# A change to a kernel

A Trainium2 kernel in raw Bass. Each change is traced through the code before it is run; then its result is given, and at the end why.

## The inputs

From the reference program:

~~~python
kernel_name = 'mk_adaln_d2_jaxref_r8_89b478'
~~~

The reference program's inputs, by name, type and shape:

~~~text
L0_attn_hidden_states: float32 [16, 256, 128]
L0_attn_Wq: float32 [128, 128]
L0_attn_bq: float32 [128]
L0_attn_Wk: float32 [128, 128]
L0_attn_bk: float32 [128]
L0_attn_Wv: float32 [128, 128]
L0_attn_bv: float32 [128]
L0_attn_Wo: float32 [128, 128]
L0_attn_bo: float32 [128]
L0_ffn_Wqkv: float32 [6, 128, 3072]
L0_ffn_q_scale: float32 [6, 64]
L0_ffn_k_scale: float32 [6, 64]
L0_ffn_Wo: float32 [6, 1024, 128]
L0_ffn_ln_g: float32 [6, 128]
L0_ffn_ln_b: float32 [6, 128]
L0_ffn_W1: float32 [6, 128, 682]
L0_ffn_b1: float32 [6, 682]
L0_ffn_W2: float32 [6, 341, 128]
L0_ffn_b2: float32 [6, 128]
L0_c: float32 [16, 128]
L0_wmod: float32 [128, 768]
L1_attn_in_proj_w: float32 [128, 512]
L1_attn_conv_w: float32 [256, 1, 4]
L1_attn_conv_b: float32 [256]
L1_attn_x_proj_w: float32 [256, 96]
L1_attn_dt_proj_w: float32 [64, 256]
L1_attn_dt_proj_b: float32 [256]
L1_attn_A_log: float32 [256, 16]
L1_attn_D_param: float32 [256]
L1_attn_out_proj_w: float32 [256, 128]
L1_ffn_W: float32 [128, 128]
L1_ffn_b: float32 [128]
L1_ffn_lora_down: float32 [4, 100]
L1_ffn_lora_up: float32 [50, 4]
L1_ffn_down_aux: float32 [100, 128]
L1_ffn_up_aux: float32 [128, 50]
L1_c: float32 [16, 128]
L1_wmod: float32 [128, 768]
~~~

## The kernel

This version passes the check below. Parts that the changes do not touch are left out, as marked.

~~~python
from contextlib import ExitStack
import numpy as np
import concourse.bass as bass
from concourse import mybir
F32 = mybir.dt.float32
BF16 = mybir.dt.bfloat16
F32R = mybir.dt.float32r
ALU = mybir.AluOpType
ACT = mybir.ActivationFunctionType
AX = mybir.AxisListType
P = 128
NB, NT = 16, 256
TT = NT // P
H0, D0 = 16, 8
HB, DB = 16, 64
INNER = HB * DB
WIN = 32
# ... lines 18 to 20 left out
NS, CH, RANK, TAPS = 16, 256, 64, 4
# ... lines 22 to 25 left out
KEYS = P + WIN
MASKED = -1e30
def wait(engine, semaphore, value):
    if isinstance(value, int) and value <= 0:
        return
    engine.wait_ge(semaphore, value)
# ... lines 32 to 34 left out
    def sb(self, name, shape, dtype=F32):
        return self.stack.enter_context(self.nc.sbuf_tensor(f"{self.stage}_{name}", shape, dtype))
    def sems(self, names):
        return [self.stack.enter_context(self.nc.semaphore(f"{self.stage}_{name}")) for name in names.split()]
# ... lines 39 to 75 left out
        for half in range(2):
# ... lines 77 to 177 left out
    def __init__(self, s, name, xn=None):
# ... lines 179 to 182 left out
        self.xn = s.sb(name + "_xn", [P, TT, P]) if xn is None else xn
        self.moment, self.var_ready, self.rstd_ready, self.normed = s.sems(
            " ".join(f"{name}_{x}" for x in ("moment", "var_ready", "rstd_ready", "normed")))
def layernorm_stats(nc, dve, ln, src, n):
    for tt in range(TT):
        last = nc.vector.bn_stats(ln.st[:, tt], src[:, tt])
# ... lines 189 to 191 left out
    for tt in range(TT):
        last = nc.vector.bn_aggr(ln.mv[:, tt], ln.st[:, tt])
# ... lines 194 to 196 left out
def layernorm_pool(nc, pool, ln, g, n):
    pool.wait_ge(ln.var_ready, n + 1)
    nc.gpsimd.tensor_tensor(ln.rstd[:], ln.var[:], g.neg_half[:, 0:TT], ALU.pow).then_inc(ln.rstd_ready, 1)
def layernorm_apply(nc, dve, ln, src, n):
    dve.wait_ge(ln.rstd_ready, n + 1)
    for tt in range(TT):
        last = nc.vector.tensor_scalar(ln.xn[:, tt], src[:, tt], ln.mv[:, tt, 0:1], ln.rstd[:, tt:tt + 1], ALU.subtract, ALU.mult)
# ... lines 204 to 208 left out
QM_PIECES = 4
class StepA:
    def __init__(self, n, odd, front, heads, tail, last):
        self.n, self.odd, self.front, self.heads, self.tail, self.last = n, odd, front, heads, tail, last
# ... lines 213 to 222 left out
def phase_a(nc, g, d, ps):
    with ExitStack() as stack:
# ... lines 225 to 230 left out
        s.Pr = s.sb("Pr", [P, 4, TT, NT]); s.PT = s.sb("PT", [P, 4, TT, NT])
# ... lines 232 to 236 left out
        s.s_done, s.max_done, s.exp_done, s.t_done, s.pt_act, s.pt_dve, s.pv_done, s.rinv_ready = s.sems(
            "s_done max_done exp_done t_done pt_act pt_dve pv_done rinv_ready")
# ... lines 239 to 242 left out
        S_BANK, T_BANK, O_BANK, FRONT_BANK, TAIL_BANK = (0, 1), (2, 3), (4, 5), 6, 7
# ... lines 244 to 266 left out
        def _(dve):
            def body(step):
                n, f, t, u = step.n, step.n + 1, step.n - 1, step.n - 2
                pf = 1 - step.odd
# ... lines 271 to 326 left out
        def _(pool):
            def body(step):
                n, f, t = step.n, step.n + 1, step.n - 1
                pf = 1 - step.odd
                if step.front:
                    layernorm_pool(nc, pool, s.l1, g, f)
                    heads = H0 // QM_PIECES
# ... lines 334 to 345 left out
        def _(act):
            def body(step):
                n, f, t, u = step.n, step.n + 1, step.n - 1, step.n - 2
                pf = 1 - step.odd
# ... lines 350 to 384 left out
        def _(pe):
            def body(step):
                n, f, t, u = step.n, step.n + 1, step.n - 1, step.n - 2
                pf, pa = 1 - step.odd, step.odd
                for slot in range(SLOTS):
# ... lines 390 to 447 left out
                    if k is not None:
                        wait_pt(pe, item, k)
                        if k == 0:
                            pe.wait_ge(s.v_ready, item + 1)
                            wait(pe, s.o_ready, item - 1)
# ... lines 453 to 459 left out
                        last.then_inc(s.pv_done, 1)
            phase_a_steps(pe, body)
ITEMS = DEPTH * NB
WCHUNKS = 6
RAW = 3
# ... lines 465 to 489 stand in the diff
        if attn and slot in LATE_SLOT:
            uses.append(("tr", LATE_SLOT[slot]))
        if front and slot in TRANSPOSE_SLOT:
# ... lines 493 to 496 left out
class Step:
    def __init__(self, n, odd, front, tail, ffn, half=None, convert=False):
        self.n, self.odd, self.front, self.tail, self.ffn, self.convert = n, odd, front, tail, ffn, convert
# ... lines 500 to 504 left out
        else:
            self.attn = True
            self.uses = self.uses_before = spare_uses(True, True, True, True)
            start = sum(len(spare_uses(*stages_of(i))) for i in range(-1, 2))
            self.halves, self.first = every * half, start + (every if odd else 0) - 2 * every
# ... lines 510 to 515 stand in the diff
def phase_b_steps(engine, body):
    def whole(n):
        stages = stages_of(n)
        items = [divmod(n + d, NB) if there else None for d, there in zip((1, 0, -1, -2), stages)]
        body(Step(n, n % 2, items[0], items[2], items[3], convert=n == -1))
    def inner(l):
        with engine.Fori(1, NB // 2 - 1) as pair:
            n, half = NB * l + 2 * pair + 1, NB // 2 * l + pair
# ... lines 524 to 527 left out
    with engine.Fori(0, DEPTH - 1) as l:
        inner(l)
        n, half = NB * l + NB - 1, NB // 2 * l + NB // 2 - 1
# ... lines 531 to 537 left out
def phase_b(nc, g, d, ps):
    with ExitStack() as stack:
        s = Store(nc, stack, "b")
        s.Wraw = s.sb("Wraw", [P, RAW, 512])
        s.Whi = s.sb("Whi", [P, 3 * INNER], F32R); s.Wlo = s.sb("Wlo", [P, 3 * INNER], F32R)
        s.Wo = s.sb("Wo", [P, INNER // P, P]); s.W1 = s.sb("W1", [P, 2 * FF]); s.W2 = s.sb("W2", [P, 3, P])
# ... lines 544 to 552 stand in the diff
        s.rrep = s.sb("rrep", [P, TT, 4, DB]); s.rb = s.sb("rb", [P, 2, NT]); s.oT = s.sb("oT", [P, HPAIRS, NT])
        s.lp = s.sb("lp", [P, 7]); s.lnp = s.sb("lnp", [P, 2])
        s.xs2 = s.sb("xs2", [P, NT]); s.xtok = s.sb("xtok", [P, TT, P]); s.xnT = s.sb("xnT", [P, NT])
        s.ha = s.sb("ha", [P, 3, NT]); s.hgate = s.sb("hgate", [P, 3, NT])
        s.ff = LayerNorm(s, "ff", s.xtok)
        s.zeroed, s.wo_in, s.w1_in, s.w2_in, s.whi_done, s.w_ready = s.sems("zeroed wo_in w1_in w2_in whi_done w_ready")
        s.xhi_done, s.xs_ready, s.proj_done, s.act_front, s.dve_uv, s.dve_red, s.pool_add = s.sems(
            "xhi_done xs_ready proj_done act_front dve_uv dve_red pool_add")
        s.clamp_done, s.pool_r, s.s_done, s.max_done, s.exp_done, s.t_done, s.pt_ready, s.before_ready = s.sems(
            "clamp_done pool_r s_done max_done exp_done t_done pt_ready before_ready")
        s.pv_done, s.rinv_ready, s.rrep_ready, s.onorm, s.lp_ready, s.lnp_ready, s.shifted, s.gelu_done, s.hg_ready, s.x_ready = s.sems(
            "pv_done rinv_ready rrep_ready onorm lp_ready lnp_ready shifted gelu_done hg_ready x_ready")
        s.wqkv_in = s.sems(" ".join(f"wqkv_in_{i}" for i in range(RAW)))
        s.normed = s.sems("normed_0 normed_1")
        s.spare_full = s.sems("spare_full_0 spare_full_1")
        s.spare_free = s.sems("spare_free_0 spare_free_1")
        block = stack.enter_context(nc.Block())
        S_BANK, F_BANK, T_BANK, O_BANK, SPARE = (0, 1), (2, 3), 4, 5, (6, 7)
        OWN, BEFORE = slice(P + WIN, P + KEYS), slice(P, P + WIN)
        def pair_at(step, slot, lag):
            if (slot - lag) % 2:
                return None, None
            p = (slot - lag) // 2
# ... lines 576 to 587 stand in the diff
                for c in pieces:
                    wait(sp, s.w_ready, WCHUNKS * l + c + 1 - RAW)
                    sp.dma_start(s.Wraw[:, c % RAW], d["L0_ffn_Wqkv"][l, :, c * 512:(c + 1) * 512]).then_inc(s.wqkv_in[c % RAW], 16)
            for l in range(DEPTH):
                load_chunks(l, range(RAW if l == 0 else WCHUNKS))
                if l:
                    sp.wait_ge(s.shifted, NB * l)
                sp.dma_start(s.Wo[:], d["L0_ffn_Wo"][l].rearrange("(c p) n -> p c n", p=P)).then_inc(s.wo_in, 16)
# ... lines 596 to 610 left out
        def _(pe):
            def body(step):
                n, f, t, u = step.n, step.n + 1, step.n - 1, step.n - 2
                pf, pa = 1 - step.odd, step.odd
                def take_spare(use):
                    bank, uses = step.spare(use)
                    wait(pe, s.spare_free[bank], uses)
                    return ps[:, SPARE[bank]]
                def give_spare(use, last):
                    last.then_inc(s.spare_full[step.spare(use)[0]], 1)
                def read_out(bank_uses):
                    bank, uses = bank_uses
                    pe.wait_ge(s.spare_free[bank], uses + 1)
# ... lines 624 to 630 stand in the diff
                    give_spare(("tr", which), last)
                def values(slot):
                    item, p = pair_at(step, slot, PAIR_PV)
                    if p is None:
                        return
                    pe.wait_ge(s.pt_ready, HPAIRS * item + p + 1)
                    pe.wait_ge(s.before_ready, HPAIRS * item + p + 1)
                    if p == 0:
                        pe.wait_ge(s.act_front, len(PIECES) * (item + 1))
                    if p % 2 == 0:
                        wait(pe, s.onorm, GROUPS * item + p // 2)
# ... lines 642 to 662 stand in the diff
                        q, k = s.qkT[:, pa, p], s.qkT[:, pa, INNER // P + p]
                        for j in range(2):
                            side = slice(j * DB, (j + 1) * DB)
                            nc.tensor.matmul(ps[:, S_BANK[j], WIN:KEYS], q[side, 0:P], k[side, 0:P], start=False, stop=False, skip_group_check=True)
                        for j in range(2):
                            side = slice(j * DB, (j + 1) * DB)
# ... lines 669 to 674 stand in the diff
                        if slot == 0:
                            pe.wait_ge(s.xs_ready, f + 1)
                        if tt == 0:
                            pe.wait_ge(s.w_ready, WCHUNKS * step.front[0] + c + 1)
                        wait(pe, s.act_front, N * f + slot - 1)
                        if slot - 2 in QK:
                            pe.wait_ge(s.dve_uv, N_QK * f + QK.index(slot - 2) + 1)
                        rows, cols = slice(tt * P, (tt + 1) * P), slice(c * 512, (c + 1) * 512)
# ... lines 683 to 697 stand in the diff
                        pe.wait_ge(s.rrep_ready, GROUPS * item + i + 1)
                        for p in range(2):
                            for tt in range(TT):
                                last = nc.tensor.transpose(bank[:, p * NT + tt * P:p * NT + (tt + 1) * P],
                                                           s.rrep[:, tt, 2 * p:2 * p + 2].rearrange("p j e -> p (j e)"), g.ident[:])
# ... lines 703 to 715 stand in the diff
                            for tt in range(TT):
                                last = nc.tensor.transpose(bank[:, tt * P:(tt + 1) * P], s.xs2[:, tt * P:(tt + 1) * P], g.ident[:])
                            give_spare(("xt", 0), last)
                        if slot == XN_SLOT:
                            bank = take_spare(("xn", 0))
                            pe.wait_ge(s.ff.normed, t + 1)
# ... lines 722 to 724 left out
                    if step.ffn is not None:
# ... lines 726 to 737 left out
                        if slot == W2_SLOT:
                            bank = take_spare(("w2", 0))
                            pe.wait_ge(s.w2_in, 32 * lu + 32)
                            pe.wait_ge(s.hg_ready, u + 1)
# ... lines 742 to 748 stand in the diff
                        transpose_qk(f, TRANSPOSE_SLOT[slot])
            phase_b_steps(pe, body)
        @block.scalar
        def _(act):
            act.wait_ge(s.zeroed, 1)
            def body(step):
                n, f, t, u = step.n, step.n + 1, step.n - 1, step.n - 2
                pf, pa = 1 - step.odd, step.odd
                def full_spare(use):
                    bank, uses = step.spare(use)
                    act.wait_ge(s.spare_full[bank], uses + 1)
                    return bank
                def store_qk(parity, which):
                    tt, four = which
# ... lines 763 to 765 left out
                def exps(slot):
                    if not step.attn or slot % 2:
                        return
                    p = slot // 2
                    act.wait_ge(s.max_done, HPAIRS * n + p + 1)
                    wait(act, s.t_done, HPAIRS * n + p - 1)
                    wait(act, s.before_ready, HPAIRS * n + p - 1)
                    for j in range(2):
                        h = 2 * p + j
                        nc.scalar.activation(s.Pr[:, p % 2, j, 0:P], ps[:, S_BANK[j], WIN:KEYS], ACT.Exp,
                                             bias=s.nm[:, h, 0:1], accum_out=s.ssum[:, h, 0:1])
                        last = nc.scalar.activation(s.Pr[:, p % 2, j, P:], ps[:, S_BANK[j], KEYS:2 * KEYS], ACT.Exp,
                                                    bias=s.nm[:, h, 1:2], accum_out=s.ssum[:, h, 1:2])
                    last.then_inc(s.exp_done, 1)
                for slot in range(SLOTS):
                    if step.convert:
                        for c in ((0, 1) if slot == 0 else (slot + 1,) if slot < WCHUNKS - 1 else ()):
                            act.wait_ge(s.wqkv_in[c % RAW], 16 * (WCHUNKS // RAW) * step.front[0] + 16 * (c // RAW) + 16)
# ... lines 784 to 789 stand in the diff
                        if c < 4:
                            i = QK.index(slot)
                            wait(act, s.dve_red, N_QK * f + i - 1)
                            nc.scalar.activation(s.sq[:, i % 2], ps[:, F_BANK[slot % 2]], ACT.Square).then_inc(s.act_front, 1)
# ... lines 794 to 811 stand in the diff
                        nc.scalar.activation(s.rb[:], ps[:, SPARE[bank]].rearrange("p (a t) -> p a t", a=2), ACT.Copy).then_inc(s.spare_free[bank], 1)
                    if step.tail is not None:
                        if slot == XN_SLOT:
                            bank = full_spare(("xn", 0))
                            act.wait_ge(s.lnp_ready, t + 1)
                            nc.scalar.activation(s.xnT[:], ps[:, SPARE[bank], 0:NT], ACT.Identity, bias=s.lnp[:, 1:2],
                                                 scale=s.lnp[:, 0:1]).then_inc(s.spare_free[bank], 1)
                    if step.ffn is not None:
                        if slot in W1_SLOT:
# ... lines 821 to 825 left out
                            nc.scalar.activation(s.ha[0:width, c], ps[0:width, SPARE[bank], 0:NT], ACT.Identity,
                                                 bias=s.lp[0:width, 1 + c:2 + c]).then_inc(s.spare_free[bank], 1)
                        if slot == GELU_SLOT:
                            for c in range(3):
                                b, uses = step.spare(("w1", c))
                                act.wait_ge(s.spare_free[b], uses + 1)
# ... lines 832 to 834 left out
                    if step.front is not None and slot in TRANSPOSE_SLOT:
                        if slot == min(TRANSPOSE_SLOT):
                            wait(act, s.s_done, HPAIRS * (f - 1))
                        store_qk(pf, TRANSPOSE_SLOT[slot])
            phase_b_steps(act, body)
        @block.vector
# ... lines 841 to 848 stand in the diff
            lower, upper = slice(0, P // 2), slice(P // 2, P)
            def split_input(item, parity, src):
                dve.wait_ge(s.x_ready, item + 1)
                wait(dve, s.proj_done, len(PIECES) * (item - 1))
                own, shifted = g.xT[lower, bass.ds(src, NT)], g.xT[upper, bass.ds(src, NT - 1)]
                nc.vector.tensor_scalar_mul(s.xhi[lower, parity], own, 1.0)
                nc.vector.tensor_scalar_mul(s.xhi[upper, parity, 1:NT], shifted, 1.0).then_inc(s.xhi_done, 1)
                dve.wait_ge(s.xhi_done, item + 1)
                nc.vector.tensor_tensor(s.xlo[lower, parity], own, s.xhi[lower, parity].bitcast(F32), ALU.subtract)
                nc.vector.tensor_tensor(s.xlo[upper, parity, 1:NT], shifted, s.xhi[upper, parity, 1:NT].bitcast(F32), ALU.subtract).then_inc(s.xs_ready, 1)
            def body(step):
                n, f, t, u = step.n, step.n + 1, step.n - 1, step.n - 2
                def full_spare(use):
                    bank, uses = step.spare(use)
                    dve.wait_ge(s.spare_full[bank], uses + 1)
                    return bank
# ... lines 865 to 869 left out
                if step.tail is not None:
                    lt, dst = known(step.tail[0]), known(step.tail[1] * NT)
                    x_lower, x_upper, x_all = g.xT[lower, bass.ds(dst, NT)], g.xT[upper, bass.ds(dst, NT - 1)], g.xT[:, bass.ds(dst, NT)]
                if step.ffn is not None:
# ... lines 874 to 929 stand in the diff
                        sin = g.rotab[:, bass.ds(lf, 1), 2 * which + 1, tt]
                        nc.vector.tensor_tensor(s.w[:, tt, c * 512:(c + 1) * 512].rearrange("p (h e) -> p h e", e=DB),
                                                ps[:, F_BANK[slot % 2]].rearrange("p (h e) -> p h e", e=DB),
                                                g.rotab[:, bass.ds(lf, 1), 2 * which, tt].broadcast_to((P, 8, DB)), ALU.mult)
                        for z in range(2):
                            last = nc.vector.tensor_tensor(turned[:, :, z], raw[:, :, 1 - z],
                                                           sin[:, :, z * (DB // 2):(z + 1) * (DB // 2)].broadcast_to((P, 8, DB // 2)), ALU.mult)
# ... lines 937 to 952 stand in the diff
                            dve.wait_ge(s.spare_free[bank], step.spare(("xt", 0))[1] + 1)
                            layernorm_stats(nc, dve, s.ff, s.xtok, t)
# ... lines 955 to 967 stand in the diff
                        bank = full_spare(("w2", 0))
                        nc.vector.scalar_tensor_tensor(out=x_end, in0=ps[:, SPARE[bank], 0:NT], scalar=s.lp[:, 0:1], in1=x_end,
                                                       op0=ALU.add, op1=ALU.add).then_inc(s.spare_free[bank], 1)
                        dve.wait_ge(s.spare_free[bank], step.spare(("w2", 0))[1] + 1)
# ... lines 972 to 975 left out
        def _(pool):
            def body(step):
                f, t, u = step.n + 1, step.n - 1, step.n - 2
                for slot in range(SLOTS):
                    if step.front is not None and slot in QK:
                        tt, c = PIECES[slot]
                        i = QK.index(slot)
# ... lines 983 to 1004 stand in the diff
SCAN_SLOT = {5: 0, 9: 1}
C_SLOT = {8 + i: i for i in range(PAIRS)}
# ... lines 1007 to 1018 left out
        self.n, self.odd, self.inner, self.delta, self.states, self.tail, self.store = n, odd, inner, delta, states, tail, store
# ... lines 1020 to 1029 left out
def phase_c(nc, g, d, ps, out):
    with ExitStack() as stack:
# ... lines 1032 to 1049 left out
        s.zb_ready, s.abs_done, s.exp_done, s.sp_done, s.delta_ready, s.du_ready, s.dA_ready, s.b_full, s.c_full = s.sems(
            "zb_ready abs_done exp_done sp_done delta_ready du_ready dA_ready b_full c_full")
# ... lines 1052 to 1057 left out
        B_BANK, C_BANK, Y_BANK, F_BANK, G_BANK, TAIL_BANK = (0, 1), (2, 3), 4, 5, 6, 7
# ... lines 1059 to 1084 left out
        def _(dve):
# ... lines 1086 to 1093 left out
            def body(step):
# ... lines 1095 to 1105 left out
                for slot in range(SLOTS):
# ... lines 1107 to 1139 left out
                    if step.states and slot in SCAN_SLOT:
                        half = SCAN_SLOT[slot]
# ... lines 1142 to 1176 left out
        def _(pool):
            def body(step):
# ... lines 1179 to 1182 left out
                for slot in range(SLOTS):
# ... lines 1184 to 1186 left out
                    if step.states:
                        for j, is_c, i in copies(slot):
                            rows = s.rows[:, j % 2]
# ... lines 1190 to 1204 left out
        def _(act):
            act.wait_ge(s.zeroed, 1)
            act.sem_inc(s.stored, 16)
            def body(step):
# ... lines 1209 to 1212 left out
                for slot in range(SLOTS):
# ... lines 1214 to 1248 left out
                    if step.delta and slot in FACTOR_SLOT:
                        if slot == min(FACTOR_SLOT):
                            act.wait_ge(s.delta_ready, f + 1)
                        for j in range(*FACTOR_SLOT[slot]):
                            half, c, i = j // NS, j % NS // (NS // 2), j // NS * (NS // 2) + j % (NS // 2)
# ... lines 1254 to 1375 left out
        g.ident = g.sb("ident", [P, P]); g.neg_half = g.sb("neg_half", [P, 2 * HB])
# ... lines 1377 to 1380 left out
        ps = stack.enter_context(nc.psum_tensor("ps", [P, 8, 512], F32))
# ... lines 1382 to 1398 left out
    half = np.arange(0, DB, 2, dtype=np.float32)
# ... lines 1400 to 1427 left out
~~~

## The check

Each version is built for the chip and then run in the instruction-level simulator with its race detector on. The run must end, and the outputs must be finite and agree with the reference within bounds. A version can fail by a data race, a semaphore race, a deadlock, NaN or inf, wrong values, a read of memory that it has not written, or a refusal by the build. The simulator fills memory that was never written with NaN and refuses most reads of bytes that still belong to an earlier tile.

## Change 1, to the kernel above

~~~diff
--- before.py
+++ after.py
@@ -465,25 +465,24 @@
 PIECES = [(0, 0), (0, 1), (0, 2), (0, 3), (1, 0), (1, 1), (1, 2), (1, 3), (0, 4), (0, 5), (1, 4), (1, 5)]
 QK = [slot for slot, (_, c) in enumerate(PIECES) if c < 4]
 N_QK = len(QK)
-POWER_SLOT = {3: 0, 7: 1}
-POOL_NORM_SLOT, NORM_SLOT = {10: 1}, {7: 0}
-TRANSPOSE_SLOT = {8: (0, 0), 10: (0, 2), 11: (0, 1), 12: (0, 3), 13: (1, 0), 14: (1, 2)}
-LATE_SLOT = {1: (1, 1), 2: (1, 3)}
 HPAIRS = HB // 2
-PAIR_T, PAIR_PV, GROUP_O = 2, 3, 6
 GROUPS = HPAIRS // 2
-WO_SLOT, RES_SLOT, XT_SLOT, STATS_SLOT, NORMED_SLOT, XN_SLOT = 4, 5, 10, 11, 14, 15
-W1_SLOT = {3: 0, 5: 1, 7: 2}
-GELU_SLOT, GATE_SLOT, W2_SLOT, END_SLOT, SPLIT_SLOT = 8, 9, 15, 15, 12
+PAIR_T, PAIR_PV = 2, 4
+SPREAD_SLOT, TURN_SLOT, SCALE_SLOT = 4, 5, 7
+DVE_NORM_SLOT, POOL_NORM_SLOT = {5: 0, 7: 1}, 10
+TRANSPOSE_SLOT = {9: (0, 0), 10: (0, 2), 11: (0, 1), 13: (1, 0), 14: (1, 2)}
+LATE_SLOT = {1: (0, 3), 3: (1, 1), 6: (1, 3)}
+WO_SLOT, RES_SLOT, XT_SLOT, STATS_SLOT, NORMED_SLOT, XN_SLOT = (4, 5), 6, 8, 9, 11, 12
+W1_SLOT = {2: 0, 3: 1, 7: 2}
+GELU_SLOT, GATE_SLOT, W2_SLOT, END_SLOT, SPLIT_SLOT = 9, 11, 15, 15, 12
 def spare_uses(front, attn, tail, ffn):
     uses = []
     for slot in range(SLOTS):
-        if tail and slot == 0:
-            uses.append(("rb", GROUPS - 1))
-        if attn and slot and slot % 4 == 0:
-            uses.append(("rb", slot // 4 - 1))
+        group = (slot - TURN_SLOT) // 4
+        if slot % 4 == TURN_SLOT % 4 and (attn if group >= 0 else tail):
+            uses.append(("rb", group % GROUPS))
         if tail:
-            uses += [(kind, 0) for at, kind in ((WO_SLOT, "wo"), (XT_SLOT, "xt"), (XN_SLOT, "xn")) if slot == at]
+            uses += [(kind, 0) for at, kind in ((WO_SLOT[0], "wo"), (XT_SLOT, "xt"), (XN_SLOT, "xn")) if slot == at]
         if ffn:
             uses += [("w1", W1_SLOT[slot])] if slot in W1_SLOT else []
             uses += [("w2", 0)] if slot == W2_SLOT else []
@@ -510,6 +509,13 @@
     def spare(self, use):
         i = self.first + self.uses.index(use)
         return i % 2, self.halves + i // 2
+    def last_spares(self, uses):
+        last = {i % 2: i for i in sorted(self.first + self.uses.index(use) for use in uses)}
+        return [(bank, self.halves + i // 2) for bank, i in last.items()]
+    def last_spares_of_before(self, uses):
+        start = self.first - len(self.uses_before)
+        last = {i % 2: i for i in sorted(start + self.uses_before.index(use) for use in uses)}
+        return [(bank, self.halves + i // 2) for bank, i in last.items()]
     def spare_of_before(self, use):
         i = self.first - len(self.uses_before) + self.uses_before.index(use)
         return i % 2, self.halves + i // 2
@@ -544,9 +550,9 @@
         s.xhi = s.sb("xhi", [P, 2, NT], F32R); s.xlo = s.sb("xlo", [P, 2, NT], F32R)
         s.w = s.sb("w", [P, TT, 2 * INNER])
         s.vt = s.sb("vt", [P, 4, 512]); s.sq = s.sb("sq", [P, 2, 512])
-        s.ss = s.sb("ss", [P, TT, 2 * HB]); s.ssm = s.sb("ssm", [P, TT, 2 * HB]); s.rn = s.sb("rn", [P, TT, 2 * HB])
+        s.ss = s.sb("ss", [P, TT, 2 * HB]); s.ssm = s.sb("ssm", [P, TT, 2 * HB]); s.tiny = s.sb("tiny", [P, HB]); s.rn = s.sb("rn", [P, TT, 2 * HB])
         s.qkT = s.sb("qkT", [P, 2, 2 * INNER // P, NT])
-        s.V = s.sb("V", [P, 2, TT, HPAIRS, 3 * DB])
+        s.V = s.sb("V", [P, 2, TT, INNER])
         s.nm = s.sb("nm", [P, HB, TT]); s.ssum = s.sb("ssum", [P, HB, TT]); s.rinv = s.sb("rinv", [P, HB, TT])
         s.Pr = s.sb("Pr", [P, 2, 2, P + KEYS])
         s.PT = s.sb("PT", [P, 2, 2, 2 * KEYS])
@@ -576,12 +582,13 @@
             if p >= 0:
                 return (step.n, p) if step.attn else (None, None)
             return (step.n - 1, p + HPAIRS) if step.tail is not None else (None, None)
-        def group_at(step, slot):
-            if slot % 4:
+        def group_at(step, slot, lag):
+            if (slot - lag) % 4:
                 return None, None
-            if slot:
-                return (step.n, slot // 4 - 1) if step.attn else (None, None)
-            return (step.n - 1, GROUPS - 1) if step.tail is not None else (None, None)
+            i = (slot - lag) // 4
+            if i >= 0:
+                return (step.n, i) if step.attn else (None, None)
+            return (step.n - 1, i + GROUPS) if step.tail is not None else (None, None)
         @block.sync
         def _(sp):
             def load_chunks(l, pieces):
@@ -624,7 +631,7 @@
                 def transpose_qk(item, which):
                     tt, four = which
                     bank = take_spare(("tr", which))
-                    pe.wait_ge(s.normed[tt], item + 1)
+                    pe.wait_ge(s.normed[tt], 2 * item + four // 2 + 1)
                     for i in range(4):
                         c = four * 4 + i
                         last = nc.tensor.transpose(bank[:, i * P:(i + 1) * P], s.w[:, tt, c * P:(c + 1) * P], g.ident[:])
@@ -642,21 +649,23 @@
                     pt, v = s.PT[:, p % 2], s.V[:, pa if slot >= PAIR_PV else 1 - pa]
                     at = p % 2 * NT
                     for j in range(2):
-                        side = slice(j * DB, j * DB + P)
-                        nc.tensor.matmul(ps[:, O_BANK, at:at + KEYS], v[:, 0, p, side], pt[:, j, 0:KEYS], start=j == 0, stop=False,
+                        side, head = slice(j * DB, (j + 1) * DB), slice((2 * p + j) * DB, (2 * p + j + 1) * DB)
+                        nc.tensor.matmul(ps[side, O_BANK, at:at + KEYS], v[:, 0, head], pt[:, j, 0:KEYS], start=True, stop=False,
                                          skip_group_check=True)
-                        last = nc.tensor.matmul(ps[:, O_BANK, at + P:at + NT], v[:, 1, p, side], pt[:, j, KEYS:KEYS + P], start=False, stop=j == 1,
+                    for j in range(2):
+                        side, head = slice(j * DB, (j + 1) * DB), slice((2 * p + j) * DB, (2 * p + j + 1) * DB)
+                        last = nc.tensor.matmul(ps[side, O_BANK, at + P:at + NT], v[:, 1, head], pt[:, j, KEYS:KEYS + P], start=False, stop=True,
                                                 skip_group_check=True)
                     last.then_inc(s.pv_done, 1)
                 for slot in range(SLOTS):
                     if step.attn and slot % 2 == 0:
                         p = slot // 2
                         if p == 0:
-                            read_out(step.spare_of_before(("tr", (1, 0))))
-                            read_out(step.spare_of_before(("tr", (1, 2))))
+                            for bank_uses in step.last_spares_of_before([("tr", use) for use in TRANSPOSE_SLOT.values()]):
+                                read_out(bank_uses)
                         if p == HPAIRS // 2:
-                            read_out(step.spare(("tr", (1, 1))))
-                            read_out(step.spare(("tr", (1, 3))))
+                            for bank_uses in step.last_spares([("tr", use) for use in LATE_SLOT.values()]):
+                                read_out(bank_uses)
                         wait(pe, s.exp_done, HPAIRS * n + p)
                         for j in range(2):
                             nc.tensor.matmul(ps[:, S_BANK[j], 0:TT * KEYS], g.ident_bf[:], g.mask_bf[:], start=True, stop=False, skip_group_check=True)
@@ -669,6 +678,15 @@
                             last = nc.tensor.matmul(ps[:, S_BANK[j], KEYS:2 * KEYS], q[side, P:NT], k[side, P - WIN:NT], start=False, stop=True,
                                                     skip_group_check=True)
                         last.then_inc(s.s_done, 1)
+                    values(slot)
+                    item, p = pair_at(step, slot, PAIR_T)
+                    if p is not None:
+                        pe.wait_ge(s.exp_done, HPAIRS * item + p + 1)
+                        wait(pe, s.pt_ready, HPAIRS * item + p)
+                        for j in range(2):
+                            nc.tensor.transpose(ps[:, T_BANK, j * NT:j * NT + P], s.Pr[:, p % 2, j, 0:P], g.ident[:])
+                            last = nc.tensor.transpose(ps[:, T_BANK, j * NT + P:(j + 1) * NT], s.Pr[:, p % 2, j, OWN], g.ident[:])
+                        last.then_inc(s.t_done, 1)
                     if step.front is not None and slot < len(PIECES):
                         tt, c = PIECES[slot]
                         N = len(PIECES)
@@ -683,15 +701,7 @@
                         nc.tensor.matmul(ps[:, F_BANK[slot % 2]], s.xlo[:, pf, rows], s.Whi[:, cols], start=True, stop=False)
                         nc.tensor.matmul(ps[:, F_BANK[slot % 2]], s.xhi[:, pf, rows], s.Wlo[:, cols], start=False, stop=False)
                         nc.tensor.matmul(ps[:, F_BANK[slot % 2]], s.xhi[:, pf, rows], s.Whi[:, cols], start=False, stop=True).then_inc(s.proj_done, 1)
-                    item, p = pair_at(step, slot, PAIR_T)
-                    if p is not None:
-                        pe.wait_ge(s.exp_done, HPAIRS * item + p + 1)
-                        wait(pe, s.pt_ready, HPAIRS * item + p)
-                        for j in range(2):
-                            nc.tensor.transpose(ps[:, T_BANK, j * NT:j * NT + P], s.Pr[:, p % 2, j, 0:P], g.ident[:])
-                            last = nc.tensor.transpose(ps[:, T_BANK, j * NT + P:(j + 1) * NT], s.Pr[:, p % 2, j, OWN], g.ident[:])
-                        last.then_inc(s.t_done, 1)
-                    item, i = group_at(step, slot)
+                    item, i = group_at(step, slot, TURN_SLOT)
                     if i is not None:
                         use = ("rb", i)
                         bank = take_spare(use)
@@ -703,13 +713,16 @@
                         give_spare(use, last)
                     if step.tail is not None:
                         lt = step.tail[0]
-                        if slot == WO_SLOT:
-                            bank = take_spare(("wo", 0))
-                            pe.wait_ge(s.onorm, GROUPS * (t + 1))
-                            pe.wait_ge(s.wo_in, 16 * lt + 16)
-                            for c in range(INNER // P):
-                                last = nc.tensor.matmul(bank[:, 0:NT], s.Wo[:, c], s.oT[:, c], start=c == 0, stop=c == INNER // P - 1)
-                            give_spare(("wo", 0), last)
+                        if slot in WO_SLOT:
+                            half = WO_SLOT.index(slot)
+                            if half == 0:
+                                bank_wo = take_spare(("wo", 0))
+                                pe.wait_ge(s.wo_in, 16 * lt + 16)
+                            pe.wait_ge(s.onorm, GROUPS * t + 2 * half + 2)
+                            for c in range(half * 4, half * 4 + 4):
+                                last = nc.tensor.matmul(bank_wo[:, 0:NT], s.Wo[:, c], s.oT[:, c], start=c == 0, stop=c == INNER // P - 1)
+                            if half == 1:
+                                give_spare(("wo", 0), last)
                         if slot == XT_SLOT:
                             bank = take_spare(("xt", 0))
                             pe.wait_ge(s.shifted, t + 1)
@@ -742,7 +755,6 @@
                             for c, (_, width) in enumerate(FF_CHUNKS):
                                 last = nc.tensor.matmul(bank[:, 0:NT], s.W2[0:width, c], s.ha[0:width, c], start=c == 0, stop=c == 2)
                             give_spare(("w2", 0), last)
-                    values(slot)
                     if step.attn and slot in LATE_SLOT:
                         transpose_qk(n, LATE_SLOT[slot])
                     if step.front is not None and slot in TRANSPOSE_SLOT:
@@ -784,6 +796,13 @@
                             if c == 0:
                                 wait(act, s.proj_done, len(PIECES) * f)
                             nc.scalar.activation(s.Whi[:, c * 512:(c + 1) * 512], s.Wraw[:, c % RAW], ACT.Copy).then_inc(s.whi_done, 1)
+                    item, p = pair_at(step, slot, PAIR_T)
+                    if p is not None:
+                        act.wait_ge(s.t_done, HPAIRS * item + p + 1)
+                        wait(act, s.pv_done, HPAIRS * item + p - 1)
+                        nc.scalar.activation(s.PT[:, p % 2].rearrange("p j (k c) -> p j k c", k=TT)[:, :, :, 0:P],
+                                             ps[:, T_BANK].rearrange("p (j k c) -> p j k c", j=2, k=TT), ACT.Copy).then_inc(s.pt_ready, 1)
+                    exps(slot)
                     if step.front is not None and slot < len(PIECES):
                         tt, c = PIECES[slot]
                         act.wait_ge(s.proj_done, len(PIECES) * f + slot + 1)
@@ -794,18 +813,9 @@
                         else:
                             if (tt, c) == (0, 4):
                                 wait(act, s.pv_done, HPAIRS * (f - 1))
-                            pairs = slice((c - 4) * 4, (c - 3) * 4)
-                            nc.scalar.activation(s.V[:, pf, tt, pairs].rearrange("p a (r e) -> p a r e", e=DB)[:, :, 0:3:2],
-                                                 ps[:, F_BANK[slot % 2]].rearrange("p (a r e) -> p a r e", r=2, e=DB),
+                            nc.scalar.activation(s.V[:, pf, tt, (c - 4) * 512:(c - 3) * 512], ps[:, F_BANK[slot % 2]],
                                                  ACT.Copy).then_inc(s.act_front, 1)
-                    item, p = pair_at(step, slot, PAIR_T)
-                    if p is not None:
-                        act.wait_ge(s.t_done, HPAIRS * item + p + 1)
-                        wait(act, s.pv_done, HPAIRS * item + p - 1)
-                        nc.scalar.activation(s.PT[:, p % 2].rearrange("p j (k c) -> p j k c", k=TT)[:, :, :, 0:P],
-                                             ps[:, T_BANK].rearrange("p (j k c) -> p j k c", j=2, k=TT), ACT.Copy).then_inc(s.pt_ready, 1)
-                    exps(slot)
-                    item, i = group_at(step, slot)
+                    item, i = group_at(step, slot, TURN_SLOT)
                     if i is not None:
                         bank = full_spare(("rb", i))
                         wait(act, s.onorm, GROUPS * item + i)
@@ -841,8 +851,9 @@
         def _(dve):
             for buffer in (s.xhi, s.xlo):
                 nc.vector.memset(buffer[:].bitcast(F32), 0.0)
-            for buffer in (s.xs2, s.ha, s.V, s.PT):
+            for buffer in (s.xs2, s.ha, s.PT):
                 nc.vector.memset(buffer[:], 0.0)
+            nc.vector.memset(s.tiny[:], 1e-24)
             nc.vector.memset(s.hgate[:], 0.0).then_inc(s.zeroed, 1)
             dve.wait_ge(s.zeroed, 1)
             dve.sem_inc(s.x_ready, NB)
@@ -874,56 +885,64 @@
                     lu, end = known(step.ffn[0]), known(step.ffn[1] * NT)
                     x_end = g.xT[:, bass.ds(end, NT)]
                     nc.vector.tensor_scalar_mul(s.lp[:], g.lparam[:, bass.ds(lu, 1), 2:9].rearrange("p a k -> p (a k)"), 1.0).then_inc(s.lp_ready, 1)
-                def divide(slot):
-                    if step.attn and slot % 4 == 3:
-                        i = slot // 4
-                        heads = slice(4 * i, 4 * i + 4)
-                        dve.wait_ge(s.exp_done, HPAIRS * n + 2 * i + 2)
-                        nc.vector.reciprocal(s.rinv[:, heads], s.ssum[:, heads]).then_inc(s.rinv_ready, 1)
-                        if i:
-                            b, uses = step.spare(("rb", i - 1))
-                            dve.wait_ge(s.spare_full[b], uses + 1)
-                        elif step.tail is not None:
-                            b, uses = step.spare(("rb", GROUPS - 1))
-                            dve.wait_ge(s.spare_full[b], uses + 1)
-                        dve.wait_ge(s.rinv_ready, GROUPS * n + i + 1)
-                        nc.vector.tensor_copy(s.rrep[:], s.rinv[:, heads].rearrange("p h (t o) -> p t h o", o=1).broadcast_to((P, TT, 4, DB))).then_inc(s.rrep_ready, 1)
-                    if slot % 4 == GROUP_O % 4:
-                        i = (slot - GROUP_O) // 4
-                        item, i = (n, i) if i >= 0 else (n - 1, i + GROUPS)
-                        if step.attn if item is n else step.tail is not None:
-                            dve.wait_ge(s.pv_done, HPAIRS * item + 2 * i + 2)
-                            if i == 0 and step.tail is not None:
-                                full_spare(("wo", 0))
-                            b, uses = step.spare(("rb", i))
-                            dve.wait_ge(s.spare_free[b], uses + 1)
-                            nc.vector.tensor_tensor(s.oT[:, 2 * i:2 * i + 2], ps[:, O_BANK].rearrange("p (a t) -> p a t", a=2), s.rb[:],
-                                                    ALU.mult).then_inc(s.onorm, 1)
+                def spread_sums(slot):
+                    item, i = group_at(step, slot, SPREAD_SLOT)
+                    if i is None:
+                        return
+                    heads = slice(4 * i, 4 * i + 4)
+                    dve.wait_ge(s.exp_done, HPAIRS * item + 2 * i + 2)
+                    nc.vector.reciprocal(s.rinv[:, heads], s.ssum[:, heads]).then_inc(s.rinv_ready, 1)
+                    if slot >= TURN_SLOT:
+                        b, uses = step.spare(("rb", i - 1))
+                        dve.wait_ge(s.spare_full[b], uses + 1)
+                    elif slot == SPREAD_SLOT and step.tail is not None:
+                        b, uses = step.spare(("rb", GROUPS - 1))
+                        dve.wait_ge(s.spare_full[b], uses + 1)
+                    elif slot < SPREAD_SLOT:
+                        b, uses = step.spare_of_before(("rb", i - 1))
+                        dve.wait_ge(s.spare_full[b], uses + 1)
+                    dve.wait_ge(s.rinv_ready, GROUPS * item + i + 1)
+                    wide = s.rinv[:, heads].rearrange("p h (t o) -> p t h o", o=1).broadcast_to((P, TT, 4, DB))
+                    nc.vector.tensor_tensor(s.rrep[:], wide, wide, ALU.max).then_inc(s.rrep_ready, 1)
+                def scale_outputs(slot):
+                    item, i = group_at(step, slot, SCALE_SLOT)
+                    if i is None:
+                        return
+                    dve.wait_ge(s.pv_done, HPAIRS * item + 2 * i + 2)
+                    if i == 0 and step.tail is not None:
+                        full_spare(("wo", 0))
+                    b, uses = step.spare(("rb", i))
+                    dve.wait_ge(s.spare_free[b], uses + 1)
+                    nc.vector.tensor_tensor(s.oT[:, 2 * i:2 * i + 2], ps[:, O_BANK].rearrange("p (a t) -> p a t", a=2), s.rb[:],
+                                            ALU.mult).then_inc(s.onorm, 1)
                 for slot in range(SLOTS):
                     if step.convert:
                         for c in ((0, 1) if slot == 0 else (slot + 1,) if slot < WCHUNKS - 1 else ()):
                             cols = slice(c * 512, (c + 1) * 512)
                             dve.wait_ge(s.whi_done, WCHUNKS * lf + c + 1)
                             nc.vector.tensor_tensor(s.Wlo[:, cols], s.Wraw[:, c % RAW], s.Whi[:, cols].bitcast(F32), ALU.subtract).then_inc(s.w_ready, 1)
-                    divide(slot)
+                    scale_outputs(slot)
+                    item, p = pair_at(step, slot, PAIR_T)
+                    if p is not None:
+                        dve.wait_ge(s.exp_done, HPAIRS * item + p + 1)
+                        wait(dve, s.pv_done, HPAIRS * item + p - 1)
+                        nc.vector.transpose(s.PT[P - WIN:P, p % 2, :, P:KEYS], s.Pr[0:WIN, p % 2, :, BEFORE]).then_inc(s.before_ready, 1)
                     if step.attn and slot % 2 == 0:
                         p = slot // 2
                         dve.wait_ge(s.s_done, HPAIRS * n + p + 1)
                         nc.vector.tensor_reduce(s.nm[:, 2 * p:2 * p + 2], ps[:, S_BANK[0]:S_BANK[1] + 1, 0:TT * KEYS].rearrange("p j (t k) -> p j t k", t=TT),
                                                 AX.X, ALU.max, negate=True).then_inc(s.max_done, 1)
-                    item, p = pair_at(step, slot, PAIR_T)
-                    if p is not None:
-                        dve.wait_ge(s.exp_done, HPAIRS * item + p + 1)
-                        wait(dve, s.pv_done, HPAIRS * item + p - 1)
-                        nc.vector.transpose(s.PT[P - WIN:P, p % 2, :, P:KEYS], s.Pr[0:WIN, p % 2, :, BEFORE]).then_inc(s.before_ready, 1)
+                    spread_sums(slot)
                     if step.front is not None and slot in QK:
                         tt, c = PIECES[slot]
                         which, i = c // 2, QK.index(slot)
                         dve.wait_ge(s.act_front, len(PIECES) * f + slot + 1)
-                        if step.attn and c == 0:
-                            for use in ((0, 1), (0, 3)) if tt == 0 else ((1, 1), (1, 3)):
-                                b, uses = step.spare_of_before(("tr", use)) if tt == 0 else step.spare(("tr", use))
+                        if step.attn and (tt, c) == (0, 0):
+                            for b, uses in step.last_spares_of_before([("tr", use) for use in TRANSPOSE_SLOT.values()]):
                                 dve.wait_ge(s.spare_full[b], uses + 1)
+                        if step.attn and (tt, c) in ((0, 3), (1, 1), (1, 3)):
+                            b, uses = step.spare(("tr", (tt, c)))
+                            dve.wait_ge(s.spare_full[b], uses + 1)
                         wait(dve, s.pool_add, N_QK * f + i - 3)
                         raw = ps[:, F_BANK[slot % 2]].rearrange("p (h z e) -> p h z e", z=2, e=DB // 2)
                         turned = s.vt[:, i % 4].rearrange("p (h z e) -> p h z e", z=2, e=DB // 2)
@@ -937,16 +956,18 @@
                         last.then_inc(s.dve_uv, 1)
                         nc.vector.tensor_reduce(s.ss[:, tt, c * 8:(c + 1) * 8], s.sq[:, i % 2].rearrange("p (h e) -> p h e", e=DB),
                                                 AX.X, ALU.add).then_inc(s.dve_red, 1)
-                        if c == 3:
+                        if c % 2:
+                            heads = slice((c - 1) * 8, (c + 1) * 8)
                             dve.wait_ge(s.dve_red, N_QK * f + i + 1)
-                            nc.vector.tensor_scalar_max(s.ssm[:, tt], s.ss[:, tt], 1e-24).then_inc(s.clamp_done, 1)
+                            nc.vector.tensor_tensor(s.ssm[:, tt, heads], s.ss[:, tt, heads], s.tiny[:], ALU.max).then_inc(s.clamp_done, 1)
                     if step.tail is not None:
                         if slot == RES_SLOT:
                             bank = full_spare(("wo", 0))
+                            nc.vector.tensor_tensor(s.xs2[lower], ps[lower, SPARE[bank], 0:NT], x_lower, ALU.add)
+                            nc.vector.tensor_tensor(s.xs2[upper, 1:NT], ps[upper, SPARE[bank], 0:NT - 1], x_upper, ALU.add).then_inc(s.shifted, 1)
+                            dve.wait_ge(s.shifted, t + 1)
                             nc.vector.tensor_tensor(x_all, ps[:, SPARE[bank], 0:NT], x_all, ALU.add).then_inc(s.spare_free[bank], 1)
                             dve.wait_ge(s.spare_free[bank], step.spare(("wo", 0))[1] + 1)
-                            nc.vector.tensor_scalar_mul(s.xs2[lower], x_lower, 1.0)
-                            nc.vector.tensor_scalar_mul(s.xs2[upper, 1:NT], x_upper, 1.0).then_inc(s.shifted, 1)
                         if slot == STATS_SLOT:
                             bank = full_spare(("xt", 0))
                             nc.vector.tensor_copy(s.xtok[:], ps[:, SPARE[bank], 0:NT].rearrange("p (t e) -> p t e", t=TT)).then_inc(s.spare_free[bank], 1)
@@ -955,13 +976,13 @@
                         if slot == NORMED_SLOT:
                             layernorm_apply(nc, dve, s.ff, s.xtok, t)
                             nc.vector.tensor_scalar_mul(s.lnp[:], g.lparam[:, bass.ds(lt, 1), 0:2].rearrange("p a k -> p (a k)"), 1.0).then_inc(s.lnp_ready, 1)
-                    if step.front is not None and slot in NORM_SLOT:
-                        tt = NORM_SLOT[slot]
-                        dve.wait_ge(s.pool_r, TT * f + tt + 1)
-                        dve.wait_ge(s.pool_add, N_QK * f + 4 * tt + 4)
-                        rows = s.w[:, tt].rearrange("p (h e) -> p h e", e=DB)
-                        nc.vector.tensor_tensor(rows, rows, s.rn[:, tt].rearrange("p (h o) -> p h o", o=1).broadcast_to((P, 2 * HB, DB)),
-                                                ALU.mult).then_inc(s.normed[tt], 1)
+                    if step.front is not None and slot in DVE_NORM_SLOT:
+                        half = DVE_NORM_SLOT[slot]
+                        heads = slice(half * HB, (half + 1) * HB)
+                        dve.wait_ge(s.pool_r, N_QK // 2 * f + half + 1)
+                        rows = s.w[:, 0, half * INNER:(half + 1) * INNER].rearrange("p (h e) -> p h e", e=DB)
+                        nc.vector.tensor_tensor(rows, rows, s.rn[:, 0, heads].rearrange("p (h o) -> p h o", o=1).broadcast_to((P, HB, DB)),
+                                                ALU.mult).then_inc(s.normed[0], 1)
                     if step.front is not None and slot == SPLIT_SLOT:
                         split_input(f + 1, step.odd, next_src)
                     if step.ffn is not None and slot == END_SLOT:
@@ -983,22 +1004,22 @@
                         pool.wait_ge(s.dve_uv, N_QK * f + i + 1)
                         rows = s.w[:, tt, c * 512:(c + 1) * 512]
                         nc.gpsimd.tensor_tensor(rows, rows, s.vt[:, i % 4], ALU.add).then_inc(s.pool_add, 1)
-                    if step.front is not None and slot in POWER_SLOT:
-                        tt = POWER_SLOT[slot]
-                        pool.wait_ge(s.clamp_done, TT * f + tt + 1)
-                        nc.gpsimd.tensor_tensor(s.rn[:, tt], s.ssm[:, tt], g.neg_half[:], ALU.pow).then_inc(s.pool_r, 1)
-                    if step.front is not None and slot in POOL_NORM_SLOT:
-                        tt = POOL_NORM_SLOT[slot]
-                        pool.wait_ge(s.pool_r, TT * f + tt + 1)
-                        pool.wait_ge(s.pool_add, N_QK * f + 4 * tt + 4)
-                        rows = s.w[:, tt].rearrange("p (h e) -> p h e", e=DB)
-                        nc.gpsimd.tensor_tensor(rows, rows, s.rn[:, tt].rearrange("p (h o) -> p h o", o=1).broadcast_to((P, 2 * HB, DB)),
-                                                ALU.mult).then_inc(s.normed[tt], 1)
+                        if c % 2:
+                            heads = slice((c - 1) * 8, (c + 1) * 8)
+                            pool.wait_ge(s.clamp_done, N_QK // 2 * f + i // 2 + 1)
+                            nc.gpsimd.tensor_tensor(s.rn[:, tt, heads], s.ssm[:, tt, heads], g.neg_half[:, 0:HB], ALU.pow).then_inc(s.pool_r, 1)
+                    if step.tail is not None and slot == STATS_SLOT:
+                        layernorm_pool(nc, pool, s.ff, g, t)
+                    if step.front is not None and slot == POOL_NORM_SLOT:
+                        for half in range(2):
+                            heads = slice(half * HB, (half + 1) * HB)
+                            pool.wait_ge(s.pool_r, N_QK // 2 * f + 2 + half + 1)
+                            rows = s.w[:, 1, half * INNER:(half + 1) * INNER].rearrange("p (h e) -> p h e", e=DB)
+                            nc.gpsimd.tensor_tensor(rows, rows, s.rn[:, 1, heads].rearrange("p (h o) -> p h o", o=1).broadcast_to((P, HB, DB)),
+                                                    ALU.mult).then_inc(s.normed[1], 1)
                     if step.ffn is not None and slot == GATE_SLOT:
                         pool.wait_ge(s.gelu_done, u + 1)
                         nc.gpsimd.tensor_tensor(s.ha[:], s.ha[:], s.hgate[:], ALU.mult).then_inc(s.hg_ready, 1)
-                    if step.tail is not None and slot == STATS_SLOT:
-                        layernorm_pool(nc, pool, s.ff, g, t)
             phase_b_steps(pool, body)
 PAIRS = NS // 2
 B_SLOT = {i: i for i in range(PAIRS)}
~~~

### Trace

1. Hunks in order.
- Slot tables: values lag 3 to 4; spread, turn and scale slots 4, 5, 7; three late transposes, five early; Wo over slots 4 and 5.
- `last_spares` and `last_spares_of_before` are new. `V` becomes [P,2,TT,INNER], `tiny` is added, `group_at` takes a lag.
- PE: `normed` counts by half; `values` writes partition halves of `O_BANK`; `values` and the Pr transposes move ahead of the projection.
- ACT: PT copy and exps move ahead of the front piece; V copy is plain.
- DVE: V memset dropped; `divide` split; guards on `w` changed; clamp per half; `xs2` from PSUM; norm in halves.
- Pool: pow per half, `pool_add` waits dropped, tt=1 norm in two halves.

2. Spare ring. A full step's uses are: 0 rb3, 1 tr(0,3), 2 w1_0, 3 w1_1, 4 tr(1,1), 5 wo, 6 rb0, 7 tr(1,3), 8 w1_2, 9 xt, 10 rb1, 11 tr(0,0), 12 tr(0,2), 13 tr(0,1), 14 xn, 15 rb2, 16 tr(1,0), 17 tr(1,2), 18 w2. That is 19, so two steps use each bank 19 times, which fits `self.halves = every * half`. For n=3, half=1: first + 2*every = start + every, one full step after n=2. PE takes in the order rb, tail, ffn, late, early, as `spare_uses` lists them.

3. Does Wo held over two slots collide with rb0? Wo is use 5 and rb0 use 6, so they have different banks. Use 7 waits for use 5 to be freed by DVE at RES slot 6. Before RES, DVE slot 6 needs s_done of pair 3 and the Square of piece 6; PE issues both the scores and the projection before the late transpose. No cycle. At slot 9, tr(0,0) waits for xt's release by DVE slot 9, which needs nothing from PE later than slot 8. Use 1 waits for the previous w2, freed at END. tr(1,0) waits for xn, freed by ACT slot 12.

4. Value matmuls. `lhsT` is `v[:, 0, head]` [128,64], output 64 partitions from 0 or 64, 160 columns. `start=True` clears the bank's bits over quadrants 0-1, then over 2-3 for j=1, as the Trainium skill's PSUM page states for `first_mm`. The second matmul covers at+128..at+256: 32 columns add, 96 overwrite. For p odd the clear also hits columns 0..255, but it clears bits, not data, and that pair is finished. Halves j=0 and j=1 never share a quadrant. The operand start partitions 0 and 64 are legal column tiles.

5. V with no memset: pieces c=4,5 and tt=0,1 write all 1024 columns, and `act_front >= 12*(item+1)` precedes pair 0. Overwriting V[pf] waits `pv_done` 8*(f-1), the end of item n-1. PT keeps its zero fill.

6. Values timing. Pair 0 runs at slot 4, pair 6 at slot 0 and pair 7 at slot 2 of the next step, with parity `1 - pa`. Pair 2 at slot 8 needs `onorm` 4n+1, given at slot 7. Pair 0 needs 4n, given at slot 3. Pair 6 needs 4(n-1)+3, given at slot 15. The scale at slot 7 needs pairs 0 and 1, done by slot 6. PT[p%2] is rewritten at slot 2p+2 after pair p-2's values at slot 2p. These close.

7. Spread. Slots 4, 8, 12 handle groups 0, 1, 2 and slot 0 handles group 3 of n-1. At slot 0 `spare_of_before(("rb", 2))` guards `rrep`; at slot 4 rb3 does; at 8 and 12 rb0 and rb1. Turn at 5, 9, 13 and 1 waits `rrep_ready`. `rb` itself is guarded by `onorm`. The new max has three free dimensions (TT, 4, DB) on two SBUF inputs; the Trainium skill's scalar-operand page gives tensor_tensor 3-D patterns, with partitions counted apart. max(x, x) is x. `uses_before` for whole steps is in omitted lines.

8. Is `w` overwritten before it is transposed? `four` equals c. Piece (0,0) waits for all five early transposes; (0,3), (1,1), (1,3) wait for their own late ones, done at PE slots 1, 3, 6 against pieces at 3, 5, 7. `qkT`: pairs 0-3 need four = 0, 2, all early; pairs 4-7 need (0,1) early and the three late. At slot 8 `last_spares` gives use 7 on the odd bank and 4 on the even; use 1 is earlier on the odd bank. All covered.

9. Norm chain. `clamp_done` and `pool_r` reach 4f+1..4f+4 at c = 1, 3 for each tt. `ssm` takes `tiny` [P,16], memset before `zeroed`; `neg_half[:, 0:HB]` matches. DVE norm at slots 5 and 7 waits 4f+1 and 4f+2, incrementing `normed[0]` twice; Pool increments `normed[1]` twice. `2 * item + four // 2 + 1` selects q or k.

10. Is the dropped `pool_add` wait a race? DVE reads `w` after `pool_r`, whose pow is issued after both adds on Pool. The Trainium skill's GPSIMD page has each core take N+1 only after its share of N, and a semaphore waits for all eight cores; so pow's completion follows the adds. The Pool norm waits for `pool_r` 4f+3 and 4f+4, raised by the pows issued after its adds. `ssm` rewriting for i=1 waits `pool_add` 8(f+1)-2, beyond the old pow. `rn` is rewritten only after a later `clamp_done`, behind the DVE norms.

11. Residual. Both `xs2` adds read old x, then `shifted` is awaited and x_all updated. Operands start on equal partitions, with one PSUM input. `xs2` was last read by xt, awaited at STATS; column 0 of the upper half stays zero. `oT` group 0 waits for full wo; wo halves wait `onorm` 4t+2 and 4t+4, matching oT[0:4] and oT[4:8].

12. FFN. xnT written at slot 12 is read by W1 at slots 2, 3, 7 of the next step, and the next write waits for xn full, issued after W1. xtok's rewrite waits for the next xt, after PE's xn read. Pool runs slot 9 rstd, 10 norm, 11 gate; gelu at ACT slot 9 precedes it. The exact waits of W1 are in omitted lines.

13. Weighing: counts, banks and reuse guards agree on all printed places. The riskiest access is DVE's read of `w` after the `pool_add` wait went; the pow's `.then_inc(s.pool_r, 1)` behind the adds closes it. The forecast is a pass, with residual risk in omitted lines and in Pool order as the detector sees it.

Verdict before the run: it passes the check (chance of passing: 80 in 100).

### Result

The version passed the check. It also gave the right result on a Trainium2 chip.

## Why change 1 passed

A near version failed with a data race:

~~~text
RaceCondition: Single-core race (core 0)
WRITE(all_xT) without proper synchronization with prior op READ(all_xT) which is DVE instruction #1062, but this WRITE is only synchronized with DVE instructions through #1057.
Prior Instruction I-11613 : DVE TensorTensor wait:S[b_spare_full_1]>=10 out=[dt.float32@b_xs2_set:[[256, 64], [1, 256]]] in=[dt.float32@ps_set+3584:[[4096, 64], [1, 256]], dt.float32@all_xT_set:[[4096, 64], [1, 256]]] op=AluOpType.add 
Current Instruction I-11615 : DVE TensorTensor out=[dt.float32@all_xT_set:[[4096, 128], [1, 256]]] in=[dt.float32@ps_set+3584:[[4096, 128], [1, 256]], dt.float32@all_xT_set:[[4096, 128], [1, 256]]] op=AluOpType.add  update:S[b_spare_free_1]++1
~~~

From that version to this one (the hunks that bear on the fault; 10 others are left out):

~~~diff
--- before.py
+++ after.py
@@ -960,4 +966,5 @@
                             nc.vector.tensor_tensor(s.xs2[lower], ps[lower, SPARE[bank], 0:NT], x_lower, ALU.add)
                             nc.vector.tensor_tensor(s.xs2[upper, 1:NT], ps[upper, SPARE[bank], 0:NT - 1], x_upper, ALU.add).then_inc(s.shifted, 1)
+                            dve.wait_ge(s.shifted, t + 1)
                             nc.vector.tensor_tensor(x_all, ps[:, SPARE[bank], 0:NT], x_all, ALU.add).then_inc(s.spare_free[bank], 1)
                             dve.wait_ge(s.spare_free[bank], step.spare(("wo", 0))[1] + 1)
~~~

The easiest place to break is the residual at `RES_SLOT`. `xs2` used to be copied from the updated x after a wait. Now two adds read PSUM and the old x (`x_lower`, `x_upper`), and then `x_all` is overwritten in place.

The second `xs2` add carries `.then_inc(s.shifted, 1)`, and `dve.wait_ge(s.shifted, t + 1)` stands before the overwrite. One increment per item makes `t + 1` exact. The increment sits on the later of two adds in one strict-FIFO queue, so it covers both.

The near version lacks only that wait at this place. Its message names the pair: I-11613 adds PSUM and `all_xT` into `b_xs2`, on 64 partitions. I-11615 writes `all_xT` on 128 partitions and increments `b_spare_free_1`. The write was synchronized with DVE only through #1057, short of the reader #1062.

The deciding rule comes from the message: a write after a read of the same bytes on the same DVE queue still needs a wait or an explicit drain. The Trainium skill measures only same-engine read-after-write as stale and gives no verdict on this order. Harm from the near version on a chip is not run.

The ten other differing hunks are not printed. The message names only `all_xT`, `b_xs2`, `ps` and the two spare semaphores, and the printed wait orders exactly the pair of instructions that it reports.

The trace in hindsight. Step 11 decided it: "then `shifted` is awaited and x_all updated" is exactly the ordering that the near version lacks. It states the order without asking what its absence would do, and step 13 ranks the dropped `pool_add` wait as the riskier place.

Recounted: 19 uses per full step, 32 columns that add and 96 that overwrite, `onorm` 4n+1 for pair 2, `last_spares` giving uses 7 and 4, and `pool_add` 8(f+1)-2.

Step 7 left `uses_before` of whole steps to omitted lines, and step 12 did so for the W1 waits. The run clears these, along with step 13's doubt about how the detector sees Pool order.

To carry over. When a copy taken after an in-place update becomes a computation from the old value before it, check that a wait that covers the last of those reads, or an explicit drain, stands before the overwrite, even on one DVE queue.
